# A change to a kernel

A Trainium2 kernel in raw Bass. Each change is traced through the code before it is run; then its result is given, and at the end why.

## The inputs

From the reference program:

~~~python
kernel_name = 'mk_metaformer_d4_conv_nhwc768_r4_90e6b5'
~~~

The reference program's inputs, by name, type and shape:

~~~text
x: float32 [1, 16, 16, 192]
L0_conv_wq: float32 [12, 16, 192]
L0_conv_bq: float32 [12, 16]
L0_conv_wk: float32 [12, 16, 192]
L0_conv_bk: float32 [12, 16]
L0_conv_wv: float32 [12, 16, 192]
L0_conv_bv: float32 [12, 16]
L0_conv_rel_pos_h: float32 [31, 16]
L0_conv_rel_pos_w: float32 [31, 16]
L0_conv_proj_w: float32 [192, 192]
L0_conv_proj_b: float32 [192]
L0_ffn_Wg: float32 [192, 8]
L0_ffn_W1: float32 [8, 192, 768]
L0_ffn_b1: float32 [8, 768]
L0_ffn_W2: float32 [8, 768, 192]
L0_ffn_b2: float32 [8, 192]
L1_conv_qkv_w: float32 [192, 576]
L1_conv_qkv_b: float32 [576]
L1_conv_proj_w: float32 [192, 192]
L1_conv_proj_b: float32 [192]
L1_conv_rel_pos_h: float32 [63, 16]
L1_conv_rel_pos_w: float32 [63, 16]
L1_ffn_Wr: float32 [192, 8]
L1_ffn_br: float32 [8]
L1_ffn_Wfc: float32 [8, 192, 768]
L1_ffn_bfc: float32 [8, 768]
L1_ffn_Wproj: float32 [8, 768, 192]
L1_ffn_bproj: float32 [8, 192]
L2_conv_qkv_w: float32 [192, 576]
L2_conv_qkv_b: float32 [576]
L2_conv_proj_w: float32 [192, 192]
L2_conv_proj_b: float32 [192]
L2_conv_rel_pos_h: float32 [63, 16]
L2_conv_rel_pos_w: float32 [63, 16]
L2_ffn_ln1_w: float32 [192]
L2_ffn_ln2_w: float32 [192]
L2_ffn_c_attn_w: float32 [576, 192]
L2_ffn_c_proj_w: float32 [192, 192]
L2_ffn_w_g: float32 [8, 192]
L2_ffn_c_fc: float32 [8, 192, 768]
L2_ffn_c_proj_e: float32 [8, 768, 192]
L3_conv_gate_w: float32 [8, 192]
L3_conv_w1: float32 [8, 768, 192]
L3_conv_b1: float32 [8, 768]
L3_conv_w2: float32 [8, 192, 768]
L3_conv_b2: float32 [8, 192]
L3_conv_ws1: float32 [768, 192]
L3_conv_bs1: float32 [768]
L3_conv_ws2: float32 [192, 768]
L3_conv_bs2: float32 [192]
L3_ffn_Wg_s: float32 [1, 192, 384]
L3_ffn_Wu_s: float32 [1, 192, 384]
L3_ffn_Wd_s: float32 [1, 384, 192]
L3_ffn_Wg_r: float32 [8, 192, 384]
L3_ffn_Wu_r: float32 [8, 192, 384]
L3_ffn_Wd_r: float32 [8, 384, 192]
L3_ffn_W_router: float32 [192, 8]
L3_ffn_expert_bias: float32 [8]
~~~

## The kernel

This version passes the check below. Parts that the changes do not touch are left out, as marked.

~~~python
from contextlib import ExitStack
import concourse.bass as bass
# ... lines 3 to 8 stand in the diff
AX = mybir.AxisListType
P = 128
SIDE = 16
T = SIDE * SIDE
TT = T // P
C = 192
KC = 2
CH = C // KC
CR = C - P
NH = 12
HD = C // NH
SLOT = 64
# ... lines 21 to 26 left out
E = 8
# ... lines 28 to 32 left out
CONST = {}
# ... lines 34 to 36 left out
    CONST[_name] = slice(_at, _at + _n)
    _at += _n
CONST_W = _at
ATTN = (dict(rel=True, eps=1e-6), dict(rel=True, eps=1e-6), dict(rel=True, eps=1e-6), dict(rel=False, eps=1e-5))
MOE = (
    dict(n=8, act="relu", b=True, rbias=False, over_all=True, cap=False, eps=1e-5),
    dict(n=8, act="gelu_tanh", b=True, rbias=True, over_all=False, cap=False, eps=1e-5),
    dict(n=8, act="gelu", b=False, rbias=False, over_all=False, cap=True, eps=1e-5),
    dict(n=9, act="gelu", b=True, rbias=False, over_all=False, cap=False, eps=1e-6),
    dict(n=9, act="glu", b=False, rbias=True, over_all=False, cap=False, eps=1e-5),
# ... lines 47 to 58 left out
DYN0 = [sum(kinds.count("dynamic") for kinds in GROUP_KINDS[:m]) for m in range(6)]
OPEN = (0, 1, None, 2, 3)
BIAS = (0, 1, None, 2, None)
# ... lines 62 to 67 stand in the diff
LN_OF = {(kind, n): TT * (k + (2 if k >= BLOCKS.index(("attn", 3)) else 1)) for k, (kind, n) in enumerate(BLOCKS)}
def metaformer_kernel(nc, a, out):
    ctx = ExitStack()
    with ctx:
        def sb(name, shape, dt=F32):
            return ctx.enter_context(nc.sbuf_tensor(name, shape, dt))
        def sem(name):
            return ctx.enter_context(nc.semaphore(name))
        x = sb("x", [P, TT, C])
        tln = sb("tln", [P, TT, C])
        stats = {eps: sb(f"stats_{name}", [P, TT, 9]) for name, eps in (("a", 1e-6), ("b", 1e-5))}
        moments = sb("moments", [P, TT, 2])
        minus_half = sb("minus_half", [P, TT])
        rstd = sb("rstd", [P, TT])
        xn = sb("xn", [P, TT, C + 1])
        xT = sb("xT", [P, KC, T])
        consts = sb("consts", [P, CONST_W])
        ident = consts[:, CONST["ident"]]
# ... lines 86 to 123 left out
        xn_hi, xn_lo = sb("xn_hi", [P, TT, 2 * P], F32R), sb("xn_lo", [P, TT, 2 * P], F32R)
# ... lines 125 to 130 left out
        rbias = sb("rbias", [P, 2, TT, E])
# ... lines 132 to 134 left out
        later = sb("later", [P, SLOTS - EARLY])
        many = sb("many", [E, E])
        block_id = sb("block_id", [1, 16])
# ... lines 138 to 148 stand in the diff
        rden = sb("rden", [P, TT])
        place = sb("place", [P, TT, E])
        spot = sb("spot", [P, TT, E])
# ... lines 152 to 156 left out
        over = sb("over", [E, E])
# ... lines 158 to 163 left out
        bank = [ctx.enter_context(nc.psum_tensor(f"bank{i}", [P, 512], F32)) for i in range(8)]
        B_QT0, B_QK, B_REL, B_V = (0, 2), (1, 2), (3, 4, 5, 6), (7, 5, 5, 5)
        B_KT, B_QT_FIRST, B_QT_SECOND, B_QT_REST = (0, 1, 2), 3, (0, 1), 4
# ... lines 167 to 173 stand in the diff
        mw_in = [sem(f"moe_small_in{i}") for i in range(5)]
        w1_in = [sem(f"expert_pair_w1_in{p}") for p in range(4)]
        w2_in = [sem(f"expert_pair_w2_in{p}") for p in range(4)]
# ... lines 177 to 181 left out
        dve_own, minus_half_ready = sem("dve_own"), sem("minus_half_ready")
        pool_ready, warm_ready = sem("pool_constants_ready"), sem("warm_up_operand_ready")
        kst_ready = sem("k_onehots_ready")
        var_ready, rstd_ready, xn_ready = sem("var_ready"), sem("rstd_ready"), sem("xn_ready")
        xT_psum, xT_act, xT_dve = sem("xT_psum"), sem("xT_act"), sem("xT_dve")
# ... lines 187 to 199 left out
        o_psum, o_ready = sem("o_psum"), sem("o_ready")
        proj_psum = sem("proj_psum")
        tables_ready, pad_ready, thirds_ready = sem("slot_tables_ready"), sem("weight_rows_cleared"), sem("lnm_cleared")
# ... lines 203 to 208 stand in the diff
        disp_ready, disp2_ready = sem("static_dispatch_ready"), sem("dynamic_dispatch_ready")
        part2_ready, comb1_ready = sem("dynamic_gate_parts_ready"), sem("dynamic_combine_half_ready")
        comb_ready, comb2_ready = sem("static_combine_ready"), sem("dynamic_combine_ready")
# ... lines 212 to 237 left out
        def split_rows(m):
            return not MOE[m]["b"]
# ... lines 240 to 269 left out
        def _(sp):
            def load_w1(m, p):
                pair, w = slice(2 * p, 2 * p + 2), a[f"M{m}_w1"]
                if m == 2:
                    sp.dma_start(rw1[0:CH, pair, 0:768], w[pair, :, 0:768].rearrange("e p n -> p e n")).then_inc(w1_in[p], 16)
                    sp.dma_start(rw1[CH:P, pair, 0:768], w[pair, 0:P - CH, 768:2 * 768].rearrange("e p n -> p e n")).then_inc(w1_in[p], 16)
                    for b in range(2):
                        at = 768 + b * 384
# ... lines 278 to 315 left out
            def load_small(m):
# ... lines 317 to 322 left out
                if MOE[m]["rbias"]:
                    for t in range(TT):
                        sp.dma_start(rbias[:, m // 4, t], a[f"M{m}_rbias"].partition_broadcast(P)).then_inc(mw_in[m], 16)
            def load_b2(m):
                sp.dma_start(ylast[P - 32:P - 32 + MOE[m]["n"], :], a[f"M{m}_b2"]).then_inc(b2_in, 16)
            sp.dma_start(x[:, :, :], a["x"].rearrange("(t p) c -> p t c", p=P)).then_inc(x_in, 16)
            sp.dma_start(ident, a["consts"][:, CONST["ident"]]).then_inc(ident_in, 16)
            sp.dma_start(wqkv[0:CH, 0], a["A0_wqkv"]).then_inc(wqkv0_in, 16)
            load_attn(0)
            sp.dma_start(consts[:, P:], a["consts"][:, P:]).then_inc(c_in, 16)
            load_small(0)
            for m in (0, 1, 3):
                sp.dma_start(b1[:, BIAS[m], 0:MOE[m]["n"] * CHUNKS], a[f"M{m}_b1"]).then_inc(b1_in, 16)
# ... lines 336 to 417 left out
        def _(pool):
            def ln(n):
                pool.wait_ge(var_ready, TT * (n + 1))
                pool.tensor_tensor(rstd[:, :], moments[:, :, 1], minus_half[:, :], ALU.pow).then_inc(rstd_ready, 1)
# ... lines 422 to 425 left out
            pool.wait_ge(xn_ready, TT)
# ... lines 427 to 434 left out
            for t in range(TT):
                at = CONST["onehot"].start + t * 2 * SIDE
                oh = consts[:, at:at + 2 * SIDE].unsqueeze(1).broadcast_to([P, NH, 2 * SIDE])
                pool.tensor_copy(k_st[:, t, :, HD:HD + 2 * SIDE], oh).then_inc(kst_ready, 1)
                at = CONST["rowhot"].start + t * SIDE
                oh = consts[:, at:at + SIDE].unsqueeze(1).broadcast_to([P, NH, SIDE])
                pool.tensor_copy(q_st[:, t, :, HD + SIDE:HD + 2 * SIDE], oh).then_inc(kst_ready, 1)
            def attn(n):
# ... lines 443 to 450 left out
                if not ATTN[n]["rel"]:
                    pool.wait_ge(qT_psum, 4 * n)
                    pool.memset(q_st[:, :, :, HD:HD + 2 * SIDE], 0.0).then_inc(q_clear, 1)
                for p in range(PAIRS):
# ... lines 455 to 459 left out
                    for h in range(2):
                        pool.tensor_copy(wide[:, h], rinv[:, p % 2, h].unsqueeze(2).broadcast_to([P, TT, 32])).then_inc(rwide_ready, 1)
            def slot_tables():
                for at in range(0, SLOTS - EARLY, CAP):
                    pool.tensor_scalar(later[:, at:at + CAP], consts[:, CONST["places"]], float(32 + at), None, ALU.add)\
                        .then_inc(tables_ready, 1)
                tables = (SLOTS - EARLY) // CAP
                pool.wait_ge(tables_ready, tables)
                pool.tensor_scalar(many[:, :], consts[0:E, CONST["iota"]], 32.0, None, ALU.mult).then_inc(tables_ready, 1)
                for k in range(4):
# ... lines 470 to 476 stand in the diff
                    ends = ((0, C), (C, 2 * P))
                for first, end in ends:
# ... lines 479 to 484 stand in the diff
                    pool.wait_ge(disp_ready, TT * m + t + 1)
                    pool.tensor_tensor(comb[:, t, 0:places].rearrange("p (e c) -> p e c", e=E),
                                       disp[:, t, 0:places].bitcast(F32).rearrange("p (e c) -> p e c", e=E),
                                       gates[:, t, 0:E].unsqueeze(2).broadcast_to([P, E, width(m)]), ALU.mult)\
                        .then_inc(comb_ready, 1)
                if MOE[m]["cap"]:
                    return
                pool.memset(comb[:, :, USED:SLOTS], 0.0).then_inc(tail_ready, 1)
                if MOE[m]["b"]:
                    n = MOE[m]["n"]
                    pool.wait_ge(tail_ready, 2 * OPEN[m] + 1)
                    pool.tensor_copy(comb[:, :, USED:USED + n], gates[:, :, 0:n]).then_inc(tail_ready, 1)
                pool.wait_ge(owner_ready, OPEN[m] + 1)
                _, ids = nc.values_load_multi_w_load_instructions(owner[0:1, 4:8], engines=[mybir.EngineType.Pool], min_val=0, max_val=E - 1)
                n1, n2 = w1_width(m), a[f"M{m}_w2"].shape[2]
                def w1_copy(d):
                    if d:
                        pool.wait_ge(hp_psum, 2 * (GROUP0[m] + SHARED[m] + STATIC_GROUPS + d))
                    else:
                        for p in range(4):
                            pool.wait_ge(w1_in[p], 16 * W1_LOADS[m])
                        pool.wait_ge(b1_row_in, 16 * (OPEN[m] + 1 if MOE[m]["b"] else 3))
# ... lines 507 to 515 left out
                pool.wait_ge(part2_ready, OPEN[m] + 1)
                for t in range(TT):
                    part = comb[:, t, EARLY:USED]
                    pool.tensor_scalar(part, later[:, 0:USED - EARLY], spot1[:, 0, t:t + 1], g21[:, t:t + 1], ALU.is_equal, ALU.mult)\
                        .then_inc(comb1_ready, 1)
                w2_copy(0)
                for d in range(1, 4):
                    w1_copy(d)
# ... lines 524 to 529 stand in the diff
            for kind, n in BLOCKS:
                if kind == "attn":
                    if n == 3:
                        ln(nln)
                        nln += 1
                    if n > 0:
                        ln(nln)
                        nln += 1
                    attn(n)
                else:
                    ln(nln)
                    nln += 1
                    moe(n)
        @block.scalar
        def _(act):
            def x_transposed(k, weight):
                kind, n = BLOCKS[k]
# ... lines 547 to 556 left out
                ins.then_inc(xT_act, 1)
            def attn(n):
                if ATTN[n]["rel"]:
                    for t in range(TT):
                        act.wait_ge(rel_psum, 4 * n + 2 * t + 2)
                        offsets = sides(n) * REL
                        act.activation(relall[:, t, 0:offsets, NH // 2:NH],
                                       bank[B_REL[2 * t + 1]][:, 0:offsets * NH // 2].rearrange("p (r n) -> p r n", n=NH // 2),
                                       ACT.Copy).then_inc(rel_act, 1)
                if n == 0:
                    act.wait_ge(pool_ready, 4)
                    for i in range(4):
                        act.wait_ge(kw_psum, i + 1)
                        act.activation(kw_rows(i, 0), kw_bank(i, HD + SIDE), ACT.Copy).then_inc(kw_act, 1)
# ... lines 571 to 581 left out
                act.activation(qT[:, 0:4, 0:P], bank[B_QT_FIRST][:, :].rearrange("p (a t) -> p a t", a=4), ACT.Copy).then_inc(qT_act, 1)
                act.wait_ge(qT_psum, 4 * n + 2)
                act.activation(qT[:, 0:2, P:T], bank[B_QT_SECOND[0]][:, 0:T].rearrange("p (a t) -> p a t", a=2), ACT.Copy).then_inc(qT_act, 1)
                if n == 0:
                    keys(2)
                def last_queries():
                    act.wait_ge(qT_psum, 4 * n + 4)
                    act.activation(qT[:, 4:6, :].rearrange("p a (t k) -> p t a k", t=TT),
                                   bank[B_QT_REST][:, :].rearrange("p (t a k) -> p t a k", t=TT, a=2), ACT.Copy).then_inc(qT_act, 1)
                def exps(p, *heads):
                    for h in heads or range(2):
                        act.wait_ge(nmax_ready, 2 * (n * PAIRS + p) + h + 1)
                        for t in range(TT):
                            act.activation(probs[:, p % 2, h, t, 0:keys_of(n, t)], scores_bank(p, h)[:, t, 0:keys_of(n, t)], ACT.Exp,
                                           bias=nmax[:, p % 2, h, t:t + 1],
                                           accum_out=rsum[:, p % 3, h, t:t + 1]).then_inc(exp_ready, 1)
                def scales(g):
# ... lines 599 to 601 left out
                    act.activation(rscale[:, (GROUPS * n + g) % 2, :], scales_bank(g), ACT.Copy).then_inc(scale_ready, 1)
                def turned(p):
                    act.wait_ge(pT_psum, n * PAIRS + p + 1)
                    act.activation(pT[:, p % 3, 0].rearrange("p h t -> p (h t)"), bank[B_PT[0]][:, :], ACT.Copy).then_inc(pT_act, 1)
# ... lines 606 to 625 left out
                    act.dma_start(b1_rows[2, E * CHUNKS:], b1T[E * CHUNKS:, 2]).then_inc(b1_out, 16)
            def moe(m):
                cfg = MOE[m]
# ... lines 629 to 635 stand in the diff
                    act.activation(xn_hi[:, :, 0:C + 1], xn[:, :, :], ACT.Copy).then_inc(xn_hi_ready, 1)
                if m == 0:
# ... lines 638 to 646 stand in the diff
                        act.wait_ge(hp_psum, 2 * at + 1)
                        if g:
                            act.wait_ge(glu_ready, g)
                        act.activation(silu_g, bank[B_HP[at % 2][0]][:, 0:HB * P], ACT.Silu).then_inc(silu_ready, 1)
                        return
                    for b in range(2):
                        act.wait_ge(hp_psum, 2 * at + b + 1)
                        if at and b:
                            act.wait_ge(hT_psum, 2 * at)
                        act.activation(hplace[:, b * 384:(b + 1) * 384], bank[B_HP[at % 2][b]][:, 0:384], FUNC[cfg["act"]])\
                            .then_inc(hp_ready, 1)
                def turned(g):
                    at = GROUP0[m] + g
                    for b in range(2 if g < sh and not glu else 1):
                        act.wait_ge(hT_psum, 2 * at + b + 1 if not glu else 2 * GROUP0[4] + g + 1)
                        act.activation(hT[:, b * 384:(b + 1) * 384], bank[B_HT[b]][:, 0:384], ACT.Copy).then_inc(hT_act, 1)
                def w1_copy(d):
                    if d:
                        act.wait_ge(hp_psum, 2 * (GROUP0[m] + sh + STATIC_GROUPS + d))
                    else:
                        for p in range(4):
                            act.wait_ge(w1_in[p], 16 * W1_LOADS[m])
                        act.wait_ge(b1_row_in, 16 * (OPEN[m] + 1 if cfg["b"] else 3))
                    act.activation(sw1[:, 0, 0:n1], rw1[:, bass.ds(ids[d], 1), 0:n1].rearrange("p a n -> p (a n)"), ACT.Copy).then_inc(w1c_act, 1)
# ... lines 671 to 682 left out
                if cfg["cap"]:
                    act.activation(xdT[:, 0, 0:slots], bank[B_XD[0]][:, 0:slots], ACT.Copy, scale=lnm[:, 0:1]).then_inc(xd_act, 1)
# ... lines 685 to 690 left out
                act.activation(xdT[:, 0, 0:slots], bank[B_XD[0]][:, 0:slots], ACT.Copy).then_inc(xd_act, 1)
# ... lines 692 to 696 left out
                act.wait_ge(owner_ready, OPEN[m] + 1)
# ... lines 698 to 700 left out
                act.wait_ge(xd2_psum, 2 * OPEN[m] + 1)
                act.activation(xdT[:, 0, EARLY:USED], bank[B_XD[0]][:, 0:USED - EARLY], ACT.Copy).then_inc(xd2_act, 1)
# ... lines 703 to 713 left out
            for k, (kind, n) in enumerate(BLOCKS):
                x_transposed(k, LN_WEIGHT.get((kind, n)))
                if kind == "attn":
                    attn(n)
                else:
                    moe(n)
        @block.tensor
        def _(pe):
            def columns(of, m, t, c):
# ... lines 723 to 729 stand in the diff
                    pe.wait_ge(xn_ready, 2 * n + t + 1)
                    for c in range(KC):
                        at, rows = (c * P, (P, CR + 1)[c]) if moe_next else (c * CH, CH)
                        if BLOCKS[k] == ("moe", 4) and c:
                            pe.matmul(bank[B_LN[t]][CR:P, P:2 * P], xn[:, t, P:C], ident, start=True, stop=True)
# ... lines 735 to 741 stand in the diff
            def attn(n, k):
                if n == 0:
                    pe.wait_ge(wqkv0_in, 16)
                else:
                    pe.wait_ge(aw_in[n], 96 if ATTN[n]["rel"] else 32)
                pe.wait_ge(xT_act, k + 1)
                pe.wait_ge(xT_dve, k + 1)
                if ATTN[n]["rel"]:
# ... lines 750 to 778 left out
                if n == 0:
                    for i in range(4):
                        half, key_rows = i // 2, range(i % 2 * (SIDE // 2), (i % 2 + 1) * (SIDE // 2))
                        for kh in key_rows:
# ... lines 783 to 785 left out
                            for head in range(2):
                                row = head * SLOT + HD + SIDE
                                at = (kh - key_rows[0]) * SIDE
# ... lines 789 to 835 left out
                def scores(p):
# ... lines 837 to 930 left out
            def moe(m, k):
                cfg = MOE[m]
                glu, sh, w = cfg["act"] == "glu", SHARED[m], width(m)
                chunks = HB if glu else CHUNKS
                tail = bank[B_TAIL]
                sums = bank[B_SUM]
                opened = []
                slots = 2 * T if cfg["cap"] else T
                def into_sum(t):
                    opened.append(t)
# ... lines 941 to 964 stand in the diff
                              start=True, stop=True).then_inc(begun_psum, 1)
                def static_tokens():
                    if sh:
                        pe.wait_ge(glu_ready if glu else hp_ready, 1 if glu else 2 * GROUP0[m] + 2)
                    pe.wait_ge(xn_hi_ready, m + 1)
                    for t in range(TT):
                        pe.wait_ge(disp_ready, TT * m + t + 1)
                        for c in range(KC):
                            for q, part in enumerate((xn_hi, xn_lo)):
                                if t == 0 and c == 0 and q == 1:
                                    pe.wait_ge(xn_lo_ready, m + 1)
                                ins = pe.matmul(bank[B_XD[c]][0:rows_of(m, c), 0:slots], columns(part, m, t, c), disp[:, t, 0:slots],
# ... lines 977 to 979 left out
                def dynamic_tokens():
                    pe.wait_ge(glu_ready if glu else hp_ready, sh + 1 if glu else 2 * (GROUP0[m] + sh) + 2)
                    for t in range(TT):
                        pe.wait_ge(disp2_ready, TT * OPEN[m] + t + 1)
# ... lines 984 to 991 left out
                def up(g):
                    at = GROUP0[m] + g
# ... lines 994 to 998 left out
                    elif kind == "static":
                        if r == 0:
                            pe.wait_ge(xd_act, m + 1)
                            if not cfg["cap"]:
                                pe.wait_ge(b1_row_in, 16 * (OPEN[m] + 1 if cfg["b"] else 3))
                        for p in range(r * n // 2, (r + 1) * n // 2):
                            pe.wait_ge(w1_in[p], 16 * W1_LOADS[m])
                    else:
                        d = DYN0[m] + r - STATIC_GROUPS
                        if r == STATIC_GROUPS:
                            pe.wait_ge(xd2_act, OPEN[m] + 1)
                            pe.wait_ge(xd2_dve, OPEN[m] + 1)
                        pe.wait_ge(w1c_act, d + 1)
                        pe.wait_ge(w1c_pool, d + 1)
                        pe.wait_ge(w1c_dve, 2 * (d + 1) - OPEN[m] - (r == ROUTED[m] - 1))
# ... lines 1014 to 1044 left out
                def turn(g):
                    at = GROUP0[m] + g
                    if g >= sh:
                        pe.wait_ge(combT_ready, TT * (ROUTED0[m] + g - sh + 1))
                    for b in range(1 if glu else 2):
                        pe.wait_ge(glu_ready if glu else hp_ready, g + 1 if glu else 2 * at + b + 1)
# ... lines 1051 to 1053 left out
                def down(g):
# ... lines 1055 to 1061 left out
                    else:
# ... lines 1063 to 1065 left out
                        pe.wait_ge(w2c_dve, 2 * (d + 1) - OPEN[m] - (r == ROUTED[m] - 1))
# ... lines 1067 to 1089 left out
                def turn_combine(r):
                    if r == 0:
                        pe.wait_ge(comb_ready, TT * (m + 1))
                    if r == STATIC_GROUPS and not cfg["cap"]:
                        pe.wait_ge(comb2_ready, TT * (OPEN[m] + 1))
                        pe.wait_ge(tail_ready, 2 * OPEN[m] + (2 if cfg["b"] else 1))
                    for t in range(TT):
                        pe.transpose(bank[B_HT[t]][:, CT], comb[:, t, r * P:(r + 1) * P], ident).then_inc(combT_psum, 1)
                def add(r):
                    last = r == ROUTED[m] - 1
                    pe.wait_ge(yp_ready, ROUTED0[m] + r + 1)
                    if last and cfg["b"]:
                        pe.wait_ge(b2_in, 16 * (OPEN[m] + 1))
                    for t in range(TT):
                        tokens = combT[:, r % 2, t * P:(t + 1) * P]
                        if last:
                            pe.matmul(bank[B_LAST[t]][:, 0:C], tokens, (yplace if cfg["cap"] else ylast)[:, :], start=True, stop=True).then_inc(sum_psum, 1)
# ... lines 1107 to 1112 left out
                if sh:
# ... lines 1114 to 1117 left out
                    first_blocks()
                    for g in range(sh):
                        turn(g)
# ... lines 1121 to 1129 stand in the diff
                    up(0)
                    up(1)
                turn_combine(0)
                if not cfg["cap"]:
                    dynamic_tokens()
                for r in range(ROUTED[m]):
# ... lines 1136 to 1138 left out
                    if r:
                        add(r - 1)
                    down(sh + r)
                add(ROUTED[m] - 1)
            pe.wait_ge(warm_ready, 1)
            nln = 0
            for k, (kind, n) in enumerate(BLOCKS):
                if (kind, n) == ("attn", 3):
                    nln += 1
                x_transposed(k, nln)
                nln += 1
                (attn if kind == "attn" else moe)(n, k)
        @block.vector
        def _(dve):
            own = [0]
            def then(ins):
                own[0] += 1
# ... lines 1156 to 1162 stand in the diff
                    then(dve.bn_stats(stats[eps][:, t, 0:6], src[:, t, :]))
                settle()
                for t in range(TT):
                    dve.bn_aggr(moments[:, t, :], stats[eps][:, t, :]).then_inc(var_ready, 1)
# ... lines 1167 to 1172 stand in the diff
                        .then_inc(xn_ready, 1)
            def x_transposed(k, weight):
                kind, n = BLOCKS[k]
                dve.wait_ge(xT_psum, TT * (k + 1))
                if weight is not None:
                    dve.wait_ge(lnm_in, 80)
                    for c in range(KC):
                        rows = rows_of(n, c) if kind == "moe" else CH
                        by = lnm[0:rows, c:c + 1] if kind == "moe" else lnw[:, weight, c:c + 1]
                        ins = dve.tensor_scalar(xT[0:rows, c, P:T], ln_bank(1, rows)[:, c], by, None, ALU.mult)
                else:
                    rows = P if kind == "moe" else CH
                    ins = dve.tensor_copy(xT[0:rows, :, P:T], ln_bank(1, rows))
                ins.then_inc(xT_dve, 1)
            def attn(n):
                src = tln if n == 3 else x
                scale = float(HD) ** -0.5
                heads = "p (h d) -> p h d"
                if ATTN[n]["rel"]:
# ... lines 1192 to 1229 left out
                def keysT(b):
                    dve.wait_ge(kT_psum, 3 * n + b + 1)
                    first = SLOT if n == 0 else 0
# ... lines 1233 to 1296 left out
                def scaled(g):
                    dve.wait_ge(scale_ready, GROUPS * n + g + 1)
                    dve.wait_ge(o_psum, GROUPS * n + g + 1)
                    dve.tensor_tensor(oT[:, g, :], bank[B_O[g]][:, 0:T], rscale[:, (GROUPS * n + g) % 2, :], ALU.mult).then_inc(o_ready, 1)
# ... lines 1301 to 1325 left out
                settle()
                at = []
                for t in range(TT):
                    dve.wait_ge(proj_psum, TT * n + t + 1)
                    then(dve.tensor_tensor((tln if n == 3 else x)[:, t], bank[B_PROJ[t]][:, 0:C], (tln if n == 3 else xb)[:, t], ALU.add))
                    at.append(own[0])
                return at
            def moe(m):
                cfg = MOE[m]
                glu, sh, w, cap = cfg["act"] == "glu", SHARED[m], width(m), cfg["cap"]
# ... lines 1336 to 1368 stand in the diff
                                              1.0, sel[:, :, :], ALU.add, ALU.mult))
                settle()
                for t in range(TT):
                    dve.tensor_tensor(disp[:, t, 0:w * E].rearrange("p (e c) -> p e c", e=E),
                                      consts[:, CONST["places"]][:, 0:w].unsqueeze(1).broadcast_to([P, E, w]),
                                      place[:, t, :].unsqueeze(2).broadcast_to([P, E, w]), ALU.is_equal).then_inc(disp_ready, 1)
# ... lines 1375 to 1381 stand in the diff
                    dve.wait_ge(expl_ready, 2 * (m + 1))
                    then(dve.tensor_tensor(chosen[:, :, :], expl[:, :, :], sel[:, :, :], ALU.mult))
                    settle()
                    then(dve.tensor_reduce(csum[:, :], chosen[:, :, :], AX.X, ALU.add))
                    if cfg["over_all"]:
                        then(dve.tensor_reduce(den[:, :], expl[:, :, :], AX.X, ALU.add))
                    settle()
                    then(dve.reciprocal(rden[:, :], (den if cfg["over_all"] else csum)[:, :]))
                    settle()
                    for t in range(TT):
                        ins = dve.tensor_scalar(gates[:, t, 0:E], chosen[:, t, :], rden[:, t:t + 1], None, ALU.mult)
                        if t == 0:
                            then(ins)
                    ins.then_inc(gates_ready, 1)
                    if not cap:
                        then(dve.scalar_tensor_tensor(g2[:, :], csum[:, :], 1.0, rden[:, :], ALU.subtract, ALU.mult))
                        then(dve.scalar_tensor_tensor(g21[:, :], csum[:, :], 2.0, rden[:, :], ALU.subtract, ALU.mult))
                def static_tokens():
# ... lines 1400 to 1402 left out
                    if cap:
                        dve.tensor_scalar(to, of, lnm[0:rows_of(m, 1), 1:2], None, ALU.mult).then_inc(xd_dve, 1)
                    else:
                        dve.tensor_copy(to, of).then_inc(xd_dve, 1)
                def dynamic_dispatch():
                    dve.wait_ge(begun_psum, OPEN[m] + 1)
# ... lines 1409 to 1414 left out
                    with nc.allow_low_precision(reason="whole numbers up to 7"):
                        dve.tensor_reduce(owner[:, :], begun[:, :, 1:E], AX.X, ALU.add).then_inc(owner_ready, 1)
# ... lines 1417 to 1422 left out
                    dve.tensor_tensor(spot2[:, :], spot1[:, 1], spot1[:, 0], ALU.subtract).then_inc(part2_ready, 1)
# ... lines 1424 to 1426 left out
                    dve.wait_ge(part2_ready, OPEN[m] + 1)
# ... lines 1428 to 1431 left out
                def glu_hidden(g):
# ... lines 1433 to 1436 left out
                    dve.tensor_tensor(hplace[:, 0:HB * P], silu_g, bank[B_HP[(GROUP0[m] + g) % 2][1]][:, 0:HB * P], ALU.mult).then_inc(glu_ready, 1)
                def w1_copy(d, i):
                    if d:
                        dve.wait_ge(hp_psum, 2 * (GROUP0[m] + sh + STATIC_GROUPS + d))
                    else:
                        for p in range(4):
                            dve.wait_ge(w1_in[p], 16 * W1_LOADS[m])
                        dve.wait_ge(b1_row_in, 16 * (OPEN[m] + 1 if cfg["b"] else 3))
# ... lines 1445 to 1463 left out
                def group_out(r):
# ... lines 1465 to 1468 left out
                    if r == ROUTED[m] - 1 and not cap:
                        dve.tensor_copy(ylast[0:P - 32, :], tail[0:P - 32, YP]).then_inc(yp_ready, 1)
                    else:
                        dve.tensor_copy(yplace[:, :], tail[:, YP]).then_inc(yp_ready, 1)
# ... lines 1473 to 1482 left out
                else:
# ... lines 1484 to 1491 left out
                    dve.wait_ge(owner_ready, OPEN[m] + 1)
# ... lines 1493 to 1500 left out
                    dve.wait_ge(xd2_psum, 2 * OPEN[m] + 2)
                    dve.tensor_copy(xdT[0:rows_of(m, 1), 1, EARLY:USED], bank[B_XD[1]][0:rows_of(m, 1), 0:USED - EARLY]).then_inc(xd2_dve, 1)
# ... lines 1503 to 1509 left out
                    for t in range(TT):
                        part = comb[:, t, EARLY:USED]
                        dve.wait_ge(disp2_ready, TT * OPEN[m] + t + 1)
                        dve.wait_ge(comb1_ready, TT * OPEN[m] + t + 1)
# ... lines 1514 to 1533 left out
                for t in range(TT):
                    dve.wait_ge(sum_psum, SUMS_OF * m + 2 + t)
                    ins = dve.tensor_tensor(x[:, t, :], bank[B_LAST[t]][:, 0:C], x[:, t, :], ALU.add)
                    if last:
                        ins.then_inc(acc_done, 1)
                    else:
                        then(ins)
                at = [own[0] - 1, own[0]]
                return at
            dve.memset(warm[:, :], 1.0).then_inc(warm_ready, 1)
            then(dve.memset(xn[:, :, C:], 1.0))
            for eps, part in stats.items():
                then(dve.memset(part[:, :, 6:8], 0.0))
                then(dve.memset(part[:, :, 8:9], C * eps))
            dve.wait_ge(x_in, 16)
            nln, at = 0, None
            for k, (kind, n) in enumerate(BLOCKS):
                if (kind, n) == ("attn", 3):
                    ln(nln, x, 1e-5, tln, src_at=at)
                    nln += 1
# ... lines 1554 to 1562 stand in the diff
def _layout(i):
    import numpy as np
    def rows(w):
# ... lines 1566 to 1573 left out
        both = np.concatenate([th[:REL], tw if n else tw[::-1]], 0).T
# ... lines 1575 to 1591 left out
    bias = [np.concatenate([i[f"L0_conv_b{n}"].reshape(C) for n in "qkv"]), i["L1_conv_qkv_b"], i["L2_conv_qkv_b"]]
# ... lines 1593 to 1649 left out
~~~

## The check

Each version is built for the chip and then run in the instruction-level simulator with its race detector on. The run must end, and the outputs must be finite and agree with the reference within bounds. A version can fail by a data race, a semaphore race, a deadlock, NaN or inf, wrong values, a read of memory that it has not written, or a refusal by the build. The simulator fills memory that was never written with NaN and refuses most reads of bytes that still belong to an earlier tile.

## Change 1, to the kernel above

~~~diff
--- before.py
+++ after.py
@@ -3,6 +3,7 @@
 from concourse import mybir
 F32 = mybir.dt.float32
 F32R = mybir.dt.float32r
+BF16 = mybir.dt.bfloat16
 U32 = mybir.dt.uint32
 ALU = mybir.AluOpType
 ACT = mybir.ActivationFunctionType
@@ -62,6 +63,8 @@
 W1_LOADS = (2, 4, 8, 10, 15)
 STATIC_GROUPS = 2
 SUMS_OF = 1 + TT
+WARM_LN, WARM_ROUTER = 3, 4
+CENTRED = (True, True, True, False, False)
 FUNC = {"relu": ACT.Relu, "gelu_tanh": ACT.Gelu_apprx_tanh, "gelu": ACT.Gelu, "glu": ACT.Silu}
 BLOCKS = (("attn", 0), ("moe", 0), ("attn", 1), ("moe", 1), ("attn", 2), ("attn", 3), ("moe", 2), ("moe", 3), ("moe", 4))
 LN_WEIGHT = {("attn", 3): 0, ("moe", 2): 1}
@@ -138,11 +141,12 @@
         logits = sb("logits", [P, TT, E])
         top8 = sb("top8", [P, TT, 8])
         top_i = sb("top_i", [P, TT, 8], U32)
-        top_f = sb("top_f", [P, TT, 2])
         nmax_l = sb("nmax_l", [P, TT])
         expl = sb("expl", [P, TT, E])
-        first = sb("first", [P, TT, E])
-        sel = sb("sel", [P, TT, E])
+        hits = sb("hits", [P, TT, 2, E])
+        first = hits[:, :, 0]
+        sel = sb("sel", [P, TT, E], BF16)
+        counting = sb("counting", [P, 2, P], BF16)
         chosen = sb("chosen", [P, TT, E])
         den = sb("den", [P, TT])
         csum = sb("csum", [P, TT])
@@ -167,7 +171,7 @@
         B_S, B_PT, B_O, B_PROJ = ((6, 7), (0, 1)), (2, 3), (4, 5, 4), (6, 7)
         B_LN, B_WARM, B_B1T = (7, 6), 0, 5
         B_HP, B_HT, B_TAIL, B_SUM = ((0, 1), (2, 3)), (5, 6), 7, 4
-        B_XD, B_LAST = (0, 1), (2, 3)
+        B_XD, B_LAST, B_COUNT = (0, 1), (2, 3), 5
         YP, CT, RT = slice(0, C), slice(HB * P, 4 * P), C
         x_in, ident_in, c_in, wqkv0_in = sem("x_in"), sem("identity_in"), sem("consts_in"), sem("first_wqkv_in")
         aw_in = [sem(f"attn_weights_in{i}") for i in range(4)]
@@ -203,6 +207,7 @@
         b1T_psum, b1T_ready = sem("b1T_psum"), sem("b1T_ready")
         r_psum, negm_ready, expl_ready = sem("router_psum"), sem("neg_logit_max_ready"), sem("exp_logits_ready")
         sel_ready, pos_psum, gates_ready = sem("selection_ready"), sem("positions_psum"), sem("gates_ready")
+        counting_ready, count_psum = sem("counting_tables_ready"), sem("counts_psum")
         blocks_ready, begun_psum, owner_ready = sem("overflow_blocks_ready"), sem("first_blocks_psum"), sem("block_owners_ready")
         ylast_clear, b2_in, tail_ready = sem("last_rows_cleared"), sem("b2_in"), sem("gate_columns_ready")
         xn_hi_ready, xn_lo_ready = sem("xn_high_ready"), sem("xn_low_ready")
@@ -470,7 +475,7 @@
                     pool.wait_ge(tables_ready, tables + 1 + k)
                     pool.tensor_scalar(block_id[:, 4 * k:4 * k + 4], consts[0:1, CONST["iota"]][:, 0:4], 4.0, float(k), ALU.mult, ALU.add)\
                         .then_inc(tables_ready, 1)
-            def moe(m):
+            def low_halves(m):
                 pool.wait_ge(xn_hi_ready, m + 1)
                 ends = ((0, C + 1),)
                 if split_rows(m):
@@ -479,6 +484,9 @@
                     at = min(first, P)
                     ins = pool.tensor_tensor(xn_lo[:, :, first:end], xn[:, :, at:at + end - first], xn_hi[:, :, first:end].bitcast(F32), ALU.subtract)
                 ins.then_inc(xn_lo_ready, 1)
+            def moe(m):
+                if not CENTRED[m]:
+                    low_halves(m)
                 pool.wait_ge(gates_ready, m + 1)
                 places = width(m) * E
                 for t in range(TT):
@@ -524,6 +532,8 @@
                     if d > 1:
                         w2_copy(d - 1)
                 w2_copy(3)
+            pool.tensor_copy(counting[:, 0], consts[:, CONST["earlier"]]).then_inc(counting_ready, 1)
+            pool.tensor_copy(counting[:, 1], consts[:, CONST["ones"]]).then_inc(counting_ready, 1)
             slot_tables()
             pool.wait_ge(tables_ready, 13)
             nln = 1
@@ -629,7 +639,16 @@
                 glu, sh = cfg["act"] == "glu", SHARED[m]
                 n1, n2 = w1_width(m), a[f"M{m}_w2"].shape[2]
                 act.wait_ge(xn_ready, LN_OF[("moe", m)])
-                if split_rows(m):
+                if CENTRED[m]:
+                    act.wait_ge(rstd_ready, LN_OF[("moe", m)] // TT)
+                    if m == 0:
+                        act.activation(xn_hi[:, :, C:C + 1], xn[:, :, C:], ACT.Copy)
+                    for t in range(TT):
+                        ins = act.activation(xn_hi[:, t, 0:C], xn[:, t, 0:C], ACT.Copy, scale=rstd[:, t:t + 1])
+                        if split_rows(m):
+                            ins = act.activation(xn_hi[:, t, C:], xn[:, t, P:C], ACT.Copy, scale=rstd[:, t:t + 1])
+                    ins.then_inc(xn_hi_ready, 1)
+                elif split_rows(m):
                     act.activation(xn_hi[:, :, 0:C], xn[:, :, 0:C], ACT.Copy)
                     act.activation(xn_hi[:, :, C:], xn[:, :, P:C], ACT.Copy).then_inc(xn_hi_ready, 1)
                 else:
@@ -638,9 +657,11 @@
                     act.wait_ge(b1_out, 32)
                     act.wait_ge(pad_ready, E)
                     act.dma_start(rw1[CR:CR + 1, :, 768:2 * 768], b1_row(0, 0, E)).then_inc(b1_row_in, 16)
+                scores = logits if cfg["rbias"] else bank[B_TAIL][:, RT:RT + TT * E].rearrange("p (t e) -> p t e", t=TT)
                 act.wait_ge(negm_ready, m + 1)
                 for t in range(TT):
-                    act.activation(expl[:, t, :], logits[:, t, :], ACT.Exp, bias=nmax_l[:, t:t + 1]).then_inc(expl_ready, 1)
+                    act.activation(expl[:, t, :], scores[:, t, :], ACT.Exp, bias=nmax_l[:, t:t + 1],
+                                   scale=rstd[:, t:t + 1] if CENTRED[m] and not cfg["rbias"] else 1.0).then_inc(expl_ready, 1)
                 def hidden(g):
                     at = GROUP0[m] + g
                     if glu:
@@ -723,7 +744,7 @@
                 return of[:, t, c * P:c * P + rows_of(m, c)]
             def x_transposed(k, n):
                 moe_next = BLOCKS[k][0] == "moe"
-                stay_warm(13 if BLOCKS[k] == ("attn", 3) else 5)
+                stay_warm(13 if BLOCKS[k] == ("attn", 3) else 5 if not moe_next or BLOCKS[k][1] > 2 else WARM_LN)
                 if k == 0:
                     pe.wait_ge(ident_in, 16)
                 for t in range(TT):
@@ -735,7 +756,8 @@
                             rows = CR
                         ins = pe.transpose(bank[B_LN[t]][0:rows, c * P:(c + 1) * P], xn[:, t, at:at + rows], ident)
                     ins.then_inc(xT_psum, 1)
-                stay_warm(2 if moe_next else 1)
+                if not moe_next:
+                    stay_warm(1)
             def stay_warm(times, b=B_WARM):
                 for _ in range(times):
                     pe.matmul(bank[b][:, 0:T], warm[:, 0:P], warm[:, :], start=True, stop=True)
@@ -941,24 +963,29 @@
                     return len(opened) == 1
                 def router():
                     pe.wait_ge(mw_in[m], {0: 16, 1: 48, 2: 48, 3: 16, 4: 48}[m])
-                    pe.wait_ge(xT_act, k + 1)
-                    pe.wait_ge(xT_dve, k + 1)
-                    for t in range(TT):
+                    for t in range(TT):
+                        if t == 0:
+                            pe.wait_ge(xT_act, k + 1)
+                        else:
+                            pe.wait_ge(xT_dve, k + 1)
                         for c in range(KC):
                             rows = (P, CR)[c]
                             ins = pe.matmul(tail[:, RT + t * E:RT + (t + 1) * E], xT[0:rows, c, t * P:(t + 1) * P],
                                             wr[0:rows, m, c, :], start=(c == 0), stop=(c == KC - 1))
                     ins.then_inc(r_psum, 1)
                 def positions():
+                    if m == 0:
+                        pe.wait_ge(counting_ready, 2)
+                    pe.wait_ge(expl_ready, TT * (m + 1))
                     pe.wait_ge(sel_ready, m + 1)
-                    earlier, ones = consts[:, CONST["earlier"]], consts[:, CONST["ones"]]
+                    earlier, ones = counting[:, 0], counting[:, 1]
                     pe.matmul(tail[:, RT + 16:RT + 16 + E], earlier, sel[:, 0, :], start=True, stop=True)
                     pe.matmul(tail[:, RT + 16 + E:RT + 16 + 2 * E], ones, sel[:, 0, :], start=True, stop=False)
-                    ins = pe.matmul(tail[:, RT + 16 + E:RT + 16 + 2 * E], earlier, sel[:, 1, :], start=False, stop=True)
+                    pe.matmul(tail[:, RT + 16 + E:RT + 16 + 2 * E], earlier, sel[:, 1, :], start=False, stop=True).then_inc(pos_psum, 1)
                     if not cfg["cap"]:
                         for t in range(TT):
-                            ins = pe.matmul(tail[0:E, RT + 32:RT + 33], sel[:, t, :], ones[:, 0:1], start=(t == 0), stop=(t == TT - 1))
-                    ins.then_inc(pos_psum, 1)
+                            ins = pe.matmul(bank[B_COUNT][0:E, 0:1], sel[:, t, :], ones[:, 0:1], start=(t == 0), stop=(t == TT - 1))
+                        ins.then_inc(count_psum, 1)
                 def first_blocks():
                     pe.wait_ge(blocks_ready, OPEN[m] + 1)
                     pe.matmul(tail[:, RT + 40:RT + 40 + E], blocks[:, 0:1].broadcast_to([E, P]), consts[0:E, CONST["earlier"]][:, 0:E],
@@ -1121,9 +1148,9 @@
                         up(sh + g)
                         down(g)
                 else:
-                    stay_warm(5)
+                    stay_warm(WARM_ROUTER)
                     positions()
-                    stay_warm(2)
+                    stay_warm(1)
                     static_tokens()
                     if not cfg["cap"]:
                         first_blocks()
@@ -1156,7 +1183,7 @@
                 ins.then_inc(dve_own, 1)
             def settle():
                 dve.wait_ge(dve_own, own[0])
-            def ln(n, src, eps, dst=xn, src_at=None, first=0, ones_column=None):
+            def ln(n, src, eps, dst=xn, src_at=None, first=0, ones_column=None, centred=False):
                 for t in range(first, TT):
                     if src_at is not None:
                         dve.wait_ge(dve_own, src_at[t])
@@ -1167,6 +1194,11 @@
                 if ones_column is not None:
                     then(dve.memset(xn[:, :, C:], ones_column))
                     settle()
+                if centred:
+                    dve.wait_ge(var_ready, TT * (n + 1))
+                    for t in range(TT):
+                        dve.tensor_scalar(dst[:, t, 0:C], src[:, t, :], moments[:, t, 0:1], None, ALU.subtract).then_inc(xn_ready, 1)
+                    return
                 dve.wait_ge(rstd_ready, n + 1)
                 for t in range(TT):
                     dve.tensor_scalar(dst[:, t, 0:C], src[:, t, :], moments[:, t, 0:1], rstd[:, t:t + 1], ALU.subtract, ALU.mult)\
@@ -1336,33 +1368,47 @@
                 n1, n2 = w1_width(m), a[f"M{m}_w2"].shape[2]
                 iota = consts[:, CONST["iota"]]
                 tail = bank[B_TAIL]
+                def low_halves():
+                    dve.wait_ge(rstd_ready, LN_OF[("moe", m)] // TT)
+                    dve.wait_ge(xn_hi_ready, m + 1)
+                    if m == 0:
+                        then(dve.tensor_tensor(xn_lo[:, :, C:C + 1], xn[:, :, C:], xn_hi[:, :, C:C + 1].bitcast(F32), ALU.subtract))
+                    for t in range(TT):
+                        for first_column, end in ((0, C), (C, 2 * P)) if split_rows(m) else ((0, C),):
+                            at = min(first_column, P)
+                            ins = dve.scalar_tensor_tensor(xn_lo[:, t, first_column:end], xn[:, t, at:at + end - first_column], rstd[:, t:t + 1],
+                                                           xn_hi[:, t, first_column:end].bitcast(F32), ALU.mult, ALU.subtract)
+                            if t < TT - 1 or end < (2 * P if split_rows(m) else C):
+                                then(ins)
+                    ins.then_inc(xn_lo_ready, 1)
+                if CENTRED[m]:
+                    low_halves()
                 dve.wait_ge(r_psum, m + 1)
                 lp = tail[:, RT:RT + TT * E].rearrange("p (t e) -> p t e", t=TT)
+                scores = lp
                 if cfg["rbias"]:
                     dve.wait_ge(mw_in[m], 48)
-                    then(dve.tensor_tensor(logits[:, :, :], lp, rbias[:, m // 4], ALU.add))
+                    if CENTRED[m]:
+                        for t in range(TT):
+                            then(dve.scalar_tensor_tensor(logits[:, t, :], lp[:, t, :], rstd[:, t:t + 1], rbias[:, m // 4, t], ALU.mult, ALU.add))
+                    else:
+                        then(dve.tensor_tensor(logits[:, :, :], lp, rbias[:, m // 4], ALU.add))
+                    settle()
+                    scores = logits
+                for t in range(TT):
+                    then(dve.max(top8[:, t, :], scores[:, t, :]))
+                settle()
+                if CENTRED[m] and not cfg["rbias"]:
+                    dve.scalar_tensor_tensor(nmax_l[:, :], top8[:, :, 0], -1.0, rstd[:, :], ALU.mult, ALU.mult).then_inc(negm_ready, 1)
                 else:
-                    then(dve.tensor_copy(logits[:, :, :], lp))
+                    dve.tensor_scalar(nmax_l[:, :], top8[:, :, 0], -1.0, None, ALU.mult).then_inc(negm_ready, 1)
+                for t in range(TT):
+                    then(dve.max_index(top_i[:, t, :], top8[:, t, :], scores[:, t, :]))
                 settle()
-                for t in range(TT):
-                    then(dve.max(top8[:, t, :], logits[:, t, :]))
+                then(dve.tensor_tensor(hits[:, :, :, :], iota.unsqueeze(1).unsqueeze(1).broadcast_to([P, TT, 2, E]),
+                                       top_i[:, :, 0:2].unsqueeze(3).broadcast_to([P, TT, 2, E]), ALU.is_equal))
                 settle()
-                dve.tensor_scalar(nmax_l[:, :], top8[:, :, 0], -1.0, None, ALU.mult).then_inc(negm_ready, 1)
-                for t in range(TT):
-                    then(dve.max_index(top_i[:, t, :], top8[:, t, :], logits[:, t, :]))
-                settle()
-                then(dve.tensor_copy(top_f[:, :, :], top_i[:, :, 0:2]))
-                settle()
-                for t in range(TT):
-                    then(dve.tensor_scalar(first[:, t, :], iota, top_f[:, t, 0:1], None, ALU.is_equal))
-                settle()
-                for t in range(TT):
-                    ins = dve.scalar_tensor_tensor(sel[:, t, :], iota, top_f[:, t, 1:2], first[:, t, :], ALU.is_equal, ALU.add)
-                    if t:
-                        ins.then_inc(sel_ready, 1)
-                    else:
-                        then(ins)
-                settle()
+                dve.tensor_tensor(sel[:, :, :], hits[:, :, 0], hits[:, :, 1], ALU.add).then_inc(sel_ready, 1)
                 dve.wait_ge(sel_ready, m + 1)
                 dve.wait_ge(pos_psum, m + 1)
                 then(dve.scalar_tensor_tensor(place[:, :, :], tail[:, RT + 16:RT + 16 + TT * E].rearrange("p (t e) -> p t e", t=TT),
@@ -1375,7 +1421,8 @@
                 def overflow():
                     if m == 0:
                         dve.wait_ge(tables_ready, 13)
-                    then(dve.tensor_scalar(over[:, 1:E], many[:, 1:E], tail[0:E, RT + 32:RT + 33], None, ALU.is_lt))
+                    dve.wait_ge(count_psum, OPEN[m] + 1)
+                    then(dve.tensor_scalar(over[:, 1:E], many[:, 1:E], bank[B_COUNT][0:E, 0:1], None, ALU.is_lt))
                     settle()
                     dve.tensor_reduce(blocks[:, :], over[:, 1:E], AX.X, ALU.add).then_inc(blocks_ready, 1)
                 def gate():
@@ -1554,9 +1601,10 @@
                     dve.wait_ge(xn_ready, 2 * nln)
                     ln(nln, tln, 1e-5)
                 elif (kind, n) == ("moe", 2):
-                    ln(nln, tln, 1e-5, src_at=at)
+                    ln(nln, tln, 1e-5, src_at=at, centred=CENTRED[n])
                 else:
-                    ln(nln, x, (ATTN if kind == "attn" else MOE)[n]["eps"], src_at=at, ones_column=0.0 if (kind, n) == ("moe", 4) else None)
+                    ln(nln, x, (ATTN if kind == "attn" else MOE)[n]["eps"], src_at=at, ones_column=0.0 if (kind, n) == ("moe", 4) else None,
+                       centred=kind == "moe" and CENTRED[n])
                 nln += 1
                 x_transposed(k, LN_WEIGHT.get((kind, n)))
                 at = (attn if kind == "attn" else moe)(n)
~~~

### Trace

1. Hunks in order.
- `BF16`, `WARM_LN, WARM_ROUTER = 3, 4`, `CENTRED` true for m = 0, 1, 2.
- `top_f` goes; `hits` [P,2,2,8]; `first` becomes a view of it; `sel` and `counting` are bf16.
- `B_COUNT = 5`; semaphores `counting_ready`, `count_psum`.
- Pool: `low_halves` only for m = 3, 4; two copies into `counting`.
- ACT: `xn_hi` scaled by `rstd`; the Exp reads `bank[B_TAIL]` directly when there is no `rbias`.
- PE: warm-up counts; router waits per t; `positions` waits on `expl_ready`; counts move to bank 5.
- DVE: `ln` centred; `low_halves`; `max` and `max_index` on `scores`; `hits` and `sel`; `overflow` waits on `count_psum`.

2. Bank 7 during routing. For m = 0, 2, 3 `rbias` is false, so `scores = lp` on DVE and the ACT `scores` is the same range, columns 192 to 207 of bank 7, all 128 partitions.
DVE order for m = 0: wait `r_psum >= 1`; two `dve.max` on bank 7; `settle()`; `nmax_l` with `.then_inc(negm_ready, 1)`; then two `dve.max_index(top_i[:, t, :], top8[:, t, :], scores[:, t, :])`, which read bank 7.
ACT order: `act.wait_ge(negm_ready, m + 1)`, then two `act.activation(expl[:, t, :], scores[:, t, :], ACT.Exp, ...)`, which read bank 7.
Does anything order the Exp against `max_index`? `negm_ready` reaches 1 before `max_index` is issued. `max_index` increments only `dve_own`, and ACT has no printed wait on it. DVE waits on `expl_ready` only in `gate()`, later. The two engines therefore read bank 7 in the same quadrants with nothing between them.
The Trainium skill, "PSUM — Partial Sum Buffer", states that two engines on one bank and quadrant at once raise `PSUM_COLLISION`, a ScalarE read against a VectorE read included, and that colliding readers mostly get wrong data. Before the change both read `logits` in SBUF, and only the single DVE copy touched bank 7. This conflict is new and is first met at m = 0.

3. PE writes to bank 7. `positions` writes columns 208 to 223. It waits `expl_ready >= TT * (m + 1)`: 2 at m = 0, 6 at m = 2, 10 at m = 4, and ACT adds 2 per layer, so the Exp reads are finished. It waits `sel_ready >= m + 1`, raised after two `settle()` calls that cover `max_index`. The PE side is closed by these two waits, which do nothing for the pair in step 2.
The router's t = 0 matmul now waits only on `xT_act`. Bank 7 is `B_LN[0]`. DVE copies `ln_bank(1, rows)`, which is token tile 1 and so bank 6. ACT's copy of tile 0 is in lines left out. The t = 1 matmul waits `xT_dve >= k + 1` before reading `xT[..., P:T]`. No fault shows in the printed lines.

4. Counts in bank 5. `count_psum` rises once per layer without `cap`: m = 0, 1, 3, 4 give 1, 2, 3, 4. `OPEN[m] + 1` gives 1, 2, 3, 4, so each wait has one increment that meets it.
Bank 5 is also `B_HT[0]` and `B_B1T`. `turn_combine(0)` writes `bank[B_HT[0]]` after `first_blocks()`, which waits `blocks_ready`; that is raised by the reduce after the `settle()` covering the read of the count. For layers with shared groups the position of `positions()` against `turn(g)` is left out, as is the b1 transpose.
`pos_psum` now sits on the third matmul and still rises once per layer.

5. `counting`. Pool writes both halves from `consts` before `slot_tables()`; the Pool wait on `c_in` lies in lines left out, ahead of the earlier `consts` reads. PE waits `counting_ready >= 2` at m = 0, the full count. Both matmul operands are bf16 with values 0 or 1, and the sums are fp32 in PSUM, so the positions stay exact.

6. Centred `ln`. The subtract waits `var_ready >= TT * (n + 1)`, covering both `bn_aggr`, and adds 2 to `xn_ready` as the old path did. For ("moe", 0), k = 1: `LN_OF` = 4, so the `rstd_ready` wait is 2; this is the second norm and Pool's second `ln`. For ("moe", 1), k = 3: 8, wait 4. For ("moe", 2), k = 6: 2·8 = 16, wait 8, and the extra norm before ("attn", 3) makes it the eighth. All three counts agree.
The next overwrite of `rstd` follows `var_ready` from the next norm, which DVE issues after `gate()` has waited on `expl_ready`. The next `bn_aggr` into `moments` comes after several settles; Pool's read of `moments` is covered by the `rstd_ready` wait in the DVE `low_halves`.

7. `xn_hi` and `xn_lo`. At m = 0 ACT writes column 192 with no increment of its own; `xn_hi_ready` rides on the last activation of the same queue. DVE reads that column after `xn_hi_ready >= 1`. The PSUM page calls the ScalarE queue strict FIFO but promises completion through an attached increment, so this order rests on the later increment and stays a small doubt. At m = 1 column 192 keeps its 1.0 and 0.0. At m = 2 `split_rows` is true: columns 192 to 255 take `xn[:, t, 128:192]`, 64 wide on both sides. At m = 3 the old path rewrites `0:C + 1`.
In the DVE `low_halves`, m = 0: t = 0 goes to `then`, t = 1 has end = C and takes `xn_lo_ready`. At m = 2 only (t = 1, end = 256) takes it. One increment per layer, and no instruction gets two.

8. Values. The router now yields logits without `rstd`. Since `rstd` is positive the top two are unchanged. The Exp computes `rstd·l − rstd·max`, and the `rbias` path forms `lp·rstd + rbias` at m = 1. `xT` is also unscaled in centred layers. Shared experts that read `xT` would then see wrong inputs; m = 3 has n = 9 and is not centred, m = 0, 1, 2 have n = 8, which fits `SHARED` being zero there, though its definition is left out.

9. Operands. `hits` compares fp32 `iota` with uint32 `top_i`; the DVE converts integers to fp32, exact for 0 to 7. Both inputs start at partition 0, with three free dims. `max_index` and `max` take one PSUM input each. `sel` is a bf16 output of an elementwise add, not a reduction; whether the builder's low-precision check reaches it, the Trainium skill does not say. An ACT Copy with a pointer `scale` takes [128,1] fp32. `first` as a strided view has shape [P,2,8]; its later readers are left out. SBUF grows by about 0.5 KiB.

10. Weighing. The printed lines show one unordered pair: ACT's Exp and DVE's `max_index` on bank 7, in every schedule at m = 0, after attention block 0, which the change barely touches. A build refusal over the bf16 `sel` or the mixed dtypes would come earlier, but no printed rule supports it. The doubts at bank 5 and column 192 are only possible. The forecast is a PSUM bank conflict; the version passes only if the detector lets two engines read one bank unordered.

Verdict before the run: it fails with a data race (chance of passing: 36 in 100).

### Result

The version failed with a data race.

~~~text
PsumBankConflict: PSUM bank conflict (core 0): Activation READ(bank7) and the earlier DVE READ(bank7) both use PSUM bank 7, partitions 0-31, and nothing orders them: the earlier instruction is DVE instruction #80 and engine Activation is only synchronized with DVE instructions through #78.
Prior Instruction I-4923 : DVE MaxIndex out=[dt.uint32@top_i_set+8:[[16, 128], [1, 8]]] in=[dt.float32@top8_set+8:[[16, 128], [1, 8]], dt.float32@bank7_set+200:[[512, 128], [1, 8]]]  update:S[dve_own]++1
Current Instruction I-1024 : ACT Activation wait:S[neg_logit_max_ready]>=1 out=[dt.float32@expl_set:[[16, 128], [1, 8]]] in=[dt.float32@bank7_set+192:[[512, 128], [1, 8]], dt.float32@nmax_l_set:[[2, 128], [1, 1]], dt.float32@rstd_set:[[2, 128], [1, 1]], 0] func=ActivationFunctionType.Exp  update:S[exp_logits_ready]++1
~~~

## Trying a fix

Step 2 found it: `MaxIndex` (DVE #80) reads bank 7 at +200 while the first Exp reads it at +192, and `neg_logit_max_ready` synchronizes only through #78. The repair tried here raises that semaphore after both `max_index` reads complete; m = 2 and m = 3 share the slip and these lines.

~~~diff
--- before.py
+++ after.py
@@ -1399,11 +1399,11 @@
                     then(dve.max(top8[:, t, :], scores[:, t, :]))
                 settle()
+                for t in range(TT):
+                    then(dve.max_index(top_i[:, t, :], top8[:, t, :], scores[:, t, :]))
+                settle()
                 if CENTRED[m] and not cfg["rbias"]:
                     dve.scalar_tensor_tensor(nmax_l[:, :], top8[:, :, 0], -1.0, rstd[:, :], ALU.mult, ALU.mult).then_inc(negm_ready, 1)
                 else:
                     dve.tensor_scalar(nmax_l[:, :], top8[:, :, 0], -1.0, None, ALU.mult).then_inc(negm_ready, 1)
-                for t in range(TT):
-                    then(dve.max_index(top_i[:, t, :], top8[:, t, :], scores[:, t, :]))
-                settle()
                 then(dve.tensor_tensor(hits[:, :, :, :], iota.unsqueeze(1).unsqueeze(1).broadcast_to([P, TT, 2, E]),
                                        top_i[:, :, 0:2].unsqueeze(3).broadcast_to([P, TT, 2, E]), ALU.is_equal))
~~~

`settle()` now waits for both `max_index` reads before the instruction that raises `negm_ready`, so the Exp follows every DVE read of the scores. The next DVE read of bank 7 waits on `pos_psum`, which follows `expl_ready` on PE. No count changes and no wait turns circular. What remains is a fault hidden so far: the bank 5 counts against left-out users, the later readers of `first`, or the numerical bounds. A pass is likelier than not. Chance of passing: 77 in 100.

The patched version passed the check.

The run confirms that raising `negm_ready` after the `settle()` behind both `max_index` reads removes the reported conflict; the patched version was not run on a chip. The patch cures the fault. It gives up the overlap of the Exp with `max_index`, also at m = 1 and m = 4, where both read `logits` in SBUF. An ACT wait on `sel_ready` before the Exp, for layers without `rbias`, is another place to mend.

## Why change 1 failed

The rule comes from the Trainium skill, "PSUM — Partial Sum Buffer": two engines on one bank and quadrant at once collide, reads against reads and disjoint columns included. A chip would be at risk whenever the reads overlap in time: that page reports status 1004 and wrong read data, a smaller share of it for small reads such as these 8 columns (not run). Before the change the copy into `logits` kept both reads in SBUF.

The trace in hindsight. Step 2 decided it, and it holds. One phrase of step 3 is too strong: the router's t = 0 matmul also waits on `mw_in[m]`, and what the change removed there is the wait on `xT_dve`.

Steps 3, 4, 5 and 8 rested on left-out lines: ACT's copy of tile 0, the other users of bank 5, Pool's wait on `c_in`, and `SHARED`. The failing run got past the build, so the bf16 `sel` and the mixed dtypes of `hits` were accepted. The patched version keeps bank 5 for the counts, the column 192 write without its own increment, and the unscaled `xT`; the simulator raised no fault there, which settles nothing about the chip.

To carry over. When a change drops the SBUF copy of a matmul result and lets ScalarE and VectorE read PSUM directly, list every access of the two engines to that bank and quadrant, and check that a completion semaphore orders each pair of accesses from different engines, even for two reads and for disjoint columns. Here the semaphore that ScalarE waited on was raised before VectorE's last read of the scores.
